# A change to a kernel

A Trainium2 kernel in raw Bass. Each change is traced through the code before it is run; then its result is given, and at the end why.

## The inputs

The reference program's inputs, by name, type and shape:

~~~text
L0_attn_h_t: float32 [8, 1024, 256]
L0_attn_W_DQ: float32 [256, 32]
L0_attn_b_DQ: float32 [32]
L0_attn_W_UQ: float32 [32, 1024]
L0_attn_b_UQ: float32 [1024]
L0_attn_W_DKV: float32 [256, 32]
L0_attn_b_DKV: float32 [32]
L0_attn_W_UK: float32 [32, 1024]
L0_attn_b_UK: float32 [1024]
L0_attn_W_UV: float32 [32, 1024]
L0_attn_b_UV: float32 [1024]
L0_attn_W_QR: float32 [32, 256]
L0_attn_b_QR: float32 [256]
L0_attn_W_KR: float32 [256, 32]
L0_attn_b_KR: float32 [32]
L0_attn_W_O: float32 [1024, 256]
L0_attn_b_O: float32 [256]
L0_ffn_g_info: float32 [12, 2, 256]
L0_ffn_W_qkv: float32 [256, 768]
L0_ffn_W_proj: float32 [256, 256]
L0_ffn_b_proj: float32 [256]
~~~

## The kernel

This version passes the check below. Parts that the changes do not touch are left out, as marked.

~~~python
import concourse.bass as bass
from concourse import mybir
from contextlib import ExitStack
F32 = mybir.dt.float32
F32R = mybir.dt.float32r
ALU = mybir.AluOpType
ACT = mybir.ActivationFunctionType
AX = mybir.AxisListType
B, S, D = 8, 1024, 256
HA, CA, DK = 8, 32, 128
HB, DB, REG = 16, 16, 5
P = 128
NC = S // P
HALF = S // 2
KD = D // P
QA_, QB_ = HA // 4, HB // 4
GA, GB = 2 * QA_, 2 * QB_
GROUPS = GA + GB
BIG = float(2.0 ** 60)
SCALE_A = float((DK + CA) ** -0.5)
SCALE_B = float(DB ** -0.5)
EPS = 1e-5
PART_K, PART_Q = (0, 0, 1), (0, 1, 0)
A_DIMS = 3 * CA
A_MAX_ROWS = A_DIMS + 2
A_ROWS = A_MAX_ROWS + 2 * HA
B_DIMS = 3 * DB
B_MAX_ROWS = B_DIMS + 2
B_ROWS = B_MAX_ROWS + 2
STEPS_A, STEPS_B = GA * NC, GB * NC
STEPS = STEPS_A + STEPS_B
# ... lines 32 to 38 stand in the diff
PACK = QB_ // 2
ROOT_OPS = 5
def max_units(kind, g):
    return [("m" + kind, g, a, c, kh, e) for c in range(4) for a in range(2) for kh in range(2) for e in range(2)]
def heads_of(kind, g):
    return (g // 2, g % 2) if kind == "a" else (g % QB_, g // QB_)
def pass_batch(b):
    more = b + 1 < B
# ... lines 47 to 66 stand in the diff
    for g in range(GA):
        units = max_units("a", g)
        extra += units[:2] + ([("fa", "a", g - 1)] if g else []) + units[2:]
    pairs = [extra[i:i + 2] for i in range(0, len(extra), 2)]
    out = [("t", 0, 0), ("t", 0, 1)]
    for b in range(B):
        jobs = pass_batch(b)
        if b >= 2:
            n = len(pairs) // (B - 2)
            mine = pairs[(b - 2) * n:(b - 1) * n] if b + 1 < B else pairs[(b - 2) * n:]
            for i in reversed(range(len(mine))):
                at = 3 + i * (len(jobs) - 4) // len(mine)
                jobs[at:at] = mine[i]
        out += jobs
    return out + [("fa", "a", GA - 1)]
def place(s, at, kind, nxt):
    units = max_units(kind, nxt)
    for i in range(NC):
        step, (u0, u1, u2, u3) = s[at + i], units[4 * i:4 * i + 4]
        if len(s) == STEPS_B and at + i < 2:
            step[1] += [u0]
            step[2] = [u1] + step[2]
# ... lines 89 to 115 left out
    for c, at in enumerate((45, 47, 53, 55)):
# ... lines 117 to 131 left out
        for c, at in enumerate((12, 13, 14, 15)):
# ... lines 133 to 142 left out
        of = 3 if three is not None and k >= three and not RV_AT <= k < RV_AT + NC else 2
        out += [(j, of) for part in step for j in part if j[0] != "rv" or j[1] == 0]
    return out
def index(jobs, used=(0, 0, 0, 0)):
    used, at, turn = list(used), {}, 0
    for j, of in jobs:
        bank = 2 if j[0] == "rv" else turn % of
        at[j] = bank, used[bank]
        used[bank] += 1
        turn = turn if j[0] == "rv" else bank + 1
    return at, tuple(used)
# ... lines 154 to 157 left out
PASS = pass_jobs()
# ... lines 159 to 167 left out
AT_TAIL, _ = index([(j, 2) for j in TAIL], U_LAST)
class Spot:
    def __init__(self, at, b=None):
        (self.bank, self.fixed), self.b = at, b
    def before(self):
# ... lines 173 to 183 left out
class Tally:
    def __init__(self, eng, sem):
        self.eng, self.sem, self.base, self.n = eng, sem, 0, 0
    def link(self, ins):
        self.n += 1
        ins.then_inc(self.sem, 1)
    def settle(self):
        self.eng.wait_ge(self.sem, self.base + self.n)
# ... lines 192 to 195 left out
def program(nc, ctx, io, out):
# ... lines 197 to 203 left out
        return nc.dram_tensor(name, shape, F32, kind="Internal").ap()
# ... lines 205 to 210 left out
    ones_d = dram("ones_d", [64 - B_MAX_ROWS, S])
# ... lines 212 to 217 left out
    with nc.sbuf_tensor("early", [P, 12288], F32) as early_:
        early = early_[:, :]
    KB = sb("KB", [P, QB_ * 2, S], F32R)
    QB = sb("QB", [P, QB_ * 2, S], F32R)
# ... lines 222 to 228 left out
    XR = sb("XR", [P, NC // 2, D])
    OA = sb("OA", [P, QA_, S])
    OB = sb("OB", [P, PACK, S])
    OS = sb("OS", [P, HALF])
# ... lines 233 to 270 left out
    Lp = take(HA * 97).rearrange("p (h c) -> p h c", h=HA)
    Rp = take(HA * 33).rearrange("p (h c) -> p h c", h=HA)
    KRp = take(HA * 33).rearrange("p (h c) -> p h c", h=HA)
    sel = take(97)
    Wuv = take(HA * CA).rearrange("p (h c) -> p h c", h=HA)
    Wo = take(HA * D).rearrange("p (h c) -> p h c", h=HA)
    buv = take(HA)
    buvb = take(HA * P).rearrange("p (h c) -> p h c", h=HA)
# ... lines 279 to 287 left out
    NH = B * NC * HB
    n2, dots, root, newton = [take(NH) for _ in range(4)]
    lnb = take(112)
    simT, small = take(B * NC), take(64)
    stats = lnb[:, 0:48].rearrange("p (c s) -> p c s", c=NC)
    mv = [lnb[:, 48 + 16 * i:64 + 16 * i].rearrange("p (c s) -> p c s", c=NC) for i in range(2)]
    rstd = [lnb[:, 80 + 8 * i:88 + 8 * i] for i in range(2)]
    var, tiny = lnb[:, 96:104], lnb[:, 104:112]
    xin, xn = [t[:, :, :, :].rearrange("p i j c -> p (i j c)").rearrange("p (b c d) -> p b c d", b=2, c=NC)
# ... lines 297 to 301 left out
    Sg = [pb(f"S{i}", 2 * HALF) for i in range(2)]
    O = pb("O", HALF)
    M = [pb(f"M{i}", HALF) for i in range(3)]
# ... lines 305 to 309 left out
    w_in = sem("w_in")
    ident_in = sem("ident_in")
    const_ready = sem("const_ready")
    sel_in = sem("sel_in")
    filled = sem("filled")
    setup_pe = sem("setup_pe")
    setup_dve = sem("setup_dve")
    x_in = [sem(f"x_in{f}") for f in range(2)]
    inv_done = sem("inv_done")
    xn_done = sem("xn_done")
    t_done = sem("t_done")
    xt_ready = sem("xt_ready")
# ... lines 322 to 325 left out
    st_out = [sem(f"st_out{i}") for i in range(RING)]
    va_out = [sem(f"va_out{i}") for i in range(2)]
    vb_out = sem("vb_out")
# ... lines 329 to 331 left out
    ones_in = sem("ones_in")
    root_in = sem("root_in")
    root_out = sem("root_out")
# ... lines 335 to 359 left out
    sha_in = sem("sha_in")
# ... lines 361 to 363 left out
    ld_b = [sem(f"ld_b{q}") for q in range(QB_)]
# ... lines 365 to 368 left out
    cos_out = sem("cos_out")
# ... lines 370 to 373 left out
    N_W = 16 * 16
    N_FILL = 7
    NUSE = len(STORES) // RING
    LD_C, LD_A, LD_B, LD_Z = 4 * 16, 3 * 16, 16 * 16, 6 * 16
    def wait_apart(eng, what, count):
        eng.wait_ge(what, count)
        eng.sem_inc(passed, 1)
# ... lines 381 to 390 left out
    def _(sp):
        def ld(dst, src):
            sp.dma_start(dst, src).then_inc(w_in, 16)
        def load_x(b):
            for f in range(2):
                sp.dma_start(xin[:, b % 2, 4 * f:4 * f + 4, :],
                             io["x"][b, f * HALF:(f + 1) * HALF, :].rearrange("(c p) d -> p c d", p=P)
                             ).then_inc(x_in[b % 2], 16)
# ... lines 399 to 424 left out
        sp.dma_start(ones_d, one_row[0:64 - B_MAX_ROWS, :]).then_inc(ones_out, 16)
        def store(b, name):
            buf, base = ring_of(b, name)
            dst = {"cq": cq_d, "kb": kb_d, "kt": kt_d, "qk": qk_d}[name[:2]][b]
            if name[:2] in ("kt", "qk"):
                dst = dst[int(name[2])]
            sp.dma_start(dst.rearrange("t p s -> p t s"), ring[buf][0:store_rows(name)]).then_inc(st_out[buf], 16)
        def stored(b, name):
            buf, base = ring_of(b, name)
            wait_apart(sp, st_out[buf], base + 16)
        def load_c(n):
            for i, part in enumerate(PART_Q):
                sp.dma_start(QA[CA * i:CA * i + CA].bitcast(F32), cq_d[n, part]).then_inc(ld_c, 16)
        def load_kb(n):
            sp.dma_start(KA[A_DIMS:A_MAX_ROWS].bitcast(F32), kb_d[n]).then_inc(ld_c, 16)
        def load_va(n):
            sp.dma_start(VA[:, :, :], va_d[n].rearrange("p (c i) -> p c i", c=NC)).then_inc(ld_va, 16)
        def load_vb(n):
            sp.dma_start(VB[:, :, :, :].rearrange("p c h d -> p (c h d)"), vb_d[n]).then_inc(ld_vb, 16)
        def load_a(n, q):
# ... lines 445 to 460 stand in the diff
            q, hf = heads_of(kind, g)
            cols = slice(hf * HALF, (hf + 1) * HALF)
            wait_apart(sp, m_free[spot.bank], spot.upto())
            sp.dma_start(sh_d[slot].rearrange("w p i -> p w i"), sh[:, :, :]).then_inc(sh_out, 16)
            wait_apart(sp, sh_out, at * 16 + 16)
            if kind == "a":
                row = A_MAX_ROWS + 8 * q
                sp.dma_start(QA[row:row + 8, cols].bitcast(F32),
                             sh_d[slot].rearrange("w (h c) i -> (w h) (c i)", h=4)).then_inc(sha_in, 16)
            else:
                src = sh_d[slot].rearrange("w (e a c) i -> e w a (c i)", e=2, a=2)
                for e in range(2):
                    rows = slice(64 * e + B_MAX_ROWS, 64 * e + B_ROWS)
                    sp.dma_start(QB[rows, 2 * q:2 * q + 2, cols].bitcast(F32), src[e]).then_inc(shb_in, 16)
        def dens(n, kind, g):
            at = n * GROUPS + (g if kind == "a" else GA + g)
            slot = g % 2
            q, hf = heads_of(kind, g)
            cols = slice(hf * HALF, (hf + 1) * HALF)
            if kind == "a":
                wait_apart(sp, dn_free, n * GA + (g + 1))
# ... lines 482 to 511 left out
        def freed(b, q):
            wait_apart(sp, e_done, b * (2 * STEPS) + 2 * (STEPS_A + NC * (QB_ + q + 1)))
        def load_z(b):
# ... lines 515 to 517 left out
            for e in range(2):
                lo = 64 * e
                dst = Zb[:, :, 8 * e:8 * e + 8].bitcast(F32)
                src = QB[:, :, 0:8].bitcast(F32)
                sp.dma_start(dst[lo:lo + B_DIMS], src[lo:lo + B_DIMS]).then_inc(z_in, 16)
                for w in range(2):
                    to, of = lo + B_DIMS + w, lo + B_DIMS + 1 - w
                    sp.dma_start(dst[to:to + 1], src[of:of + 1]).then_inc(z_in, 16)
        def passing(j):
            kind = j[0]
            if kind == "x":
                wait_apart(sp, xn_done, 2 * (j[1] - 2) + 2)
                load_x(j[1])
            elif kind == "first":
                wait_apart(sp, sel_in, 2 * HA * 16)
                wait_apart(sp, zeros_in, 2 * 16)
                wait_apart(sp, ones_out, 16)
                for name in ("cq", "kt0", "kb", "kt1"):
                    stored(0, name)
                load_c(0)
# ... lines 538 to 543 stand in the diff
            elif kind in STORES and j[2] == 1:
                spot = pass_spot(j)
                wait_apart(sp, m_free[spot.bank], spot.upto())
                store(j[1], kind)
            elif kind == "va":
                b, spot = j[1], pass_spot(j)
                wait_apart(sp, m_free[spot.bank], spot.upto())
                sp.dma_start(va_d[b], VAs[:, b % 2, :]).then_inc(va_out[b % 2], 16)
            elif kind == "v" and j[2] == NC - 1:
                spot = pass_spot(j)
                wait_apart(sp, m_free[spot.bank], spot.upto())
                sp.dma_start(vb_d[j[1]], VB[:, :, :, :].rearrange("p c h d -> p (c h d)")).then_inc(vb_out, 16)
            elif kind == "fa":
                if j[2]:
                    wait_apart(sp, sha_in, j[2] * 16)
                shift(0, "a", j[2], pass_spot(j))
        prime(sp, out_done)
        for j in PASS:
            passing(j)
        def masks_out():
            for f in range(2):
                spot = pass_spot(("mt", f))
                wait_apart(sp, m_free[spot.bank], spot.upto())
# ... lines 567 to 575 stand in the diff
                if before and g == 0:
                    load_residual(b, 1)
# ... lines 578 to 593 stand in the diff
                if g:
                    dens(n, "a", g - 1)
                elif before:
                    dens(b, "b", GB - 1)
                if before:
                    if g == 0:
                        freed(b, 3)
                        load_b(n, 3)
                        wait_apart(sp, pv_done, b * STEPS + STEPS)
                        load_vb(n)
                    if g == 2:
                        store_out(b, 1, [a_spot(n, b, ("po", c)) for c in range(4, NC)])
                if g == 3:
                    load_z(n)
                if g:
# ... lines 609 to 614 stand in the diff
                if g + 1 < GB:
                    shift(b, "b", g + 1, b_spot(b, last, ("fa", "b", g + 1)))
                elif not last:
                    shift(n, "a", 0, b_spot(b, last, ("fa", "a", 0)))
                if g:
                    dens(b, "b", g - 1)
                else:
                    dens(b, "a", GA - 1)
                if g == 0:
                    load_residual(b, 0)
                if not last:
                    if g == 1:
# ... lines 627 to 630 left out
                        load_va(n)
# ... lines 632 to 654 left out
    def _(pool):
        nc.gpsimd.memset(ident[:, :], 0.0).then_inc(ident_in, 1)
        pool.wait_ge(ident_in, 1)
        nc.gpsimd.affine_select(out=ident[:, :], in_=ident[:, :], compare_op=ALU.not_equal, fill=1.0, base=0,
                                pattern=[[-1, P]], channel_multiplier=1).then_inc(const_ready, 1)
        fills = [(one_row[:, :], 1.0), (zero[:, :], 0.0), (KA[96:P].bitcast(F32), 0.0), (latT[96:97, :], 1.0),
                 (ones32[:, :], 1.0), (VB[:, :, :, :], 1.0), (QA[96:P, :].bitcast(F32), 1.0)]
        pool.wait_ge(const_ready, 1)
# ... lines 663 to 665 left out
        def normalise(b):
            i = b % 2
            pool.wait_ge(inv_done, b + 1)
            if b >= 2:
                pool.wait_ge(t_done, 2 * (b - 2) + 2)
            for f in range(2):
                for c in range(4 * f, 4 * f + 4):
                    last = nc.gpsimd.tensor_scalar(xn[:, i, c, :], xin[:, i, c, :], mv[i][:, c, 0:1], rstd[i][:, c:c + 1],
                                                   ALU.subtract, ALU.mult)
                last.then_inc(xn_done, 1)
        def split_cq(b):
# ... lines 677 to 679 left out
            buf, base = ring_of(b, "cq")
            if base:
                pool.wait_ge(st_out[buf], base)
            hi, lo = ring[buf][0:CA, 0, :], ring[buf][0:CA, 1, :]
# ... lines 684 to 696 stand in the diff
        def add_pair(n, i):
            k = 2 * i + 1
            if n or i:
                wait_apart(pool, dn_done, n * PAIRS + i)
            wait_apart(pool, e_done, n * (2 * STEPS) + (2 * k + 2))
            nc.gpsimd.tensor_tensor(SUM[:, :, :], probs(k - 1), probs(k), ALU.add).then_inc(summed, 1)
        def residual(b, f):
            part = XR[:, :, :]
            wait_apart(pool, xr_in, b * 32 + f * 16 + 16)
            nc.gpsimd.tensor_tensor(part, part, cst[:, :].unsqueeze(1).to_broadcast([P, 4, D]), ALU.add
                                    ).then_inc(xr_ready, 1)
        def scale(n, kind, g):
            at = n * GROUPS + (g if kind == "a" else GA + g)
            slot = g % 2
            q, hf = heads_of(kind, g)
            cols = slice(hf * HALF, (hf + 1) * HALF)
            wait_apart(pool, rb_in[slot], n * (GROUPS * 8) + ((g if kind == "a" else GA + g) // 2 * 16 + 16))
            wait_apart(pool, o_free, at + 1)
            if kind == "b" and q % 2:
                part, dst = OS[:, :], OB[:, q // 2, cols]
                nc.gpsimd.tensor_tensor(part, part, RB[:, slot, :], ALU.mult).then_inc(scaled, 1)
                wait_apart(pool, scaled, n * 4 + (g // 2 + 1))
                wait_apart(pool, o_done, n * GROUPS + (GA + g))
                nc.gpsimd.tensor_tensor(dst, dst, part, ALU.add).then_inc(o_done, 1)
            else:
                dst = OA[:, q, cols] if kind == "a" else OB[:, q // 2, cols]
                nc.gpsimd.tensor_tensor(dst, dst, RB[:, slot, :], ALU.mult).then_inc(o_done, 1)
        def a_steps(n, b, before):
            for i in range(PAIRS):
# ... lines 726 to 734 left out
                if not before and i == 6:
                    pool.wait_ge(st_out[3], NUSE * B * 16)
                    nc.gpsimd.memset(Z[:, :].bitcast(F32), 0.0).then_inc(z_clear, 1)
        def b_steps(b, last):
            n = b + 1
            residual(b, 0)
            for g in range(GB):
                if g < 2:
                    scale(b, "a", GA - 2 + g)
# ... lines 744 to 749 left out
        b_steps(B - 1, True)
        residual(B - 1, 1)
        scale(B - 1, "b", GB - 2)
# ... lines 753 to 760 stand in the diff
                _, b, f = j
                act.wait_ge(t_done, 2 * b + f + 1)
# ... lines 763 to 769 stand in the diff
                act.wait_ge(sim_done, 2 * j[1] + 4)
                nc.scalar.activation(root[:, cols], n2[:, cols], ACT.Sqrt).then_inc(cos_out, 1)
            elif kind == "q":
# ... lines 773 to 777 left out
                nc.scalar.activation(sq[c // 4][:, c % 4, :], M4[spot.bank][:, 0:D], ACT.Square)
                at = b * (NC * HB) + HB * c
                nc.scalar.activation(dots[:, at:at + HB], M4[spot.bank][:, D:D + HB], ACT.Copy
                                     ).then_inc(m_free[spot.bank], 1)
            elif kind in STORES and kind != "cq":
                _, b, hf = j
                spot, rows = pass_spot(j), store_rows(kind)
                buf, base = ring_of(b, kind)
                if hf == 0 and base:
                    act.wait_ge(st_out[buf], base)
                act.wait_ge(m_full[spot.bank], spot.upto())
                nc.scalar.activation(ring[buf][0:rows, 0, hf * HALF:(hf + 1) * HALF].bitcast(F32R),
                                     M4[spot.bank][0:rows, :], ACT.Copy).then_inc(hi_done, 1)
            elif kind == "v":
# ... lines 792 to 795 left out
                elif c == 0:
                    act.wait_ge(vb_out, b * 16)
                act.wait_ge(m_full[spot.bank], spot.upto())
                nc.scalar.activation(values_of(c), M4[spot.bank][:, 0:D].rearrange("p (h w d) -> p h w d", w=2, h=HB // 2),
                                     ACT.Copy).then_inc(m_free[spot.bank], 1)
            elif kind == "va":
                b, spot = j[1], pass_spot(j)
                if b >= 2:
                    act.wait_ge(va_out[b % 2], b // 2 * 16)
# ... lines 805 to 811 stand in the diff
            if step >= 4:
                act.wait_ge(pv_done, step - 3)
                if 4 <= k < STEPS_A + 4:
                    act.wait_ge(summed, n * PAIRS + ((k - 4) // 2 + 1))
            for pair in range(2):
                act.wait_ge(s_full, n * (2 * STEPS) + (2 * k + pair + 1))
                nc.scalar.activation(probs(k)[:, 2 * pair:2 * pair + 2, :],
                                     Sg[pair][:, :].rearrange("p (j s) -> p j s", j=2), ACT.Exp,
                                     scale=SCALE_A if kind == "a" else SCALE_B).then_inc(e_done, 1)
        def take_out(n, kind, g):
            at = GA + g if kind == "b" else g
            q, hf = heads_of(kind, g)
            cols = slice(hf * HALF, (hf + 1) * HALF)
            act.wait_ge(pv_done, n * STEPS + NC * (at + 1))
            if kind == "a":
                nc.scalar.activation(OA[:, q, cols], O[:, :], ACT.Copy).then_inc(o_free, 1)
# ... lines 828 to 831 left out
            else:
                nc.scalar.activation(OB[:, q // 2, cols], O[:, :], ACT.Copy).then_inc(o_free, 1)
# ... lines 834 to 873 left out
            a_steps(b + 1, b, True)
        b_steps(B - 1, True)
        take_out(B - 1, "b", GB - 1)
# ... lines 877 to 898 stand in the diff
                _, b, f = j
                pe.wait_ge(xn_done, 2 * b + f + 1)
                if b:
                    pe.wait_ge(xt_ready, 2 * (b - 1) + f + 1)
                for k in range(KD):
                    for c in range(4):
                        done = nc.tensor.transpose(Sg[f][:, HALF * k + P * c:HALF * k + P * (c + 1)],
                                                   xn[:, b % 2, 4 * f + c, P * k:P * (k + 1)], ident[:, :])
# ... lines 907 to 911 left out
            if kind in ("ma", "fa", "mt"):
                job(j, spot, 0, None)
                return
            if spot.fixed:
                pe.wait_ge(m_free[spot.bank], spot.before())
            m, b = M4[spot.bank], j[1]
            if kind in ("lat", "qk0", "qk1", "qk2", "qk3"):
                hf = j[2]
                if kind == "lat":
                    pe.wait_ge(xt_ready, 2 * b + hf + 1)
                    if b and hf == 0:
                        pe.wait_ge(cq_split, b)
                    w, rows = Wlat, 96
                else:
                    w, rows = Wqkv[:, :, P * int(kind[2]):P * int(kind[2]) + P], P
# ... lines 927 to 948 left out
        def job(j, spot, n, b, last_batch=False):
# ... lines 950 to 952 left out
            elif spot.bank == 2 and spot.fixed in (R0[2], R1[2]):
                pe.wait_ge(dn_free, b * GA + GA)
            elif not (spot.b is None and spot.fixed == 0):
                pe.wait_ge(m_free[spot.bank], spot.before())
            m = M4[spot.bank]
            if kind in ("ma", "mb"):
# ... lines 959 to 969 left out
                else:
                    if fresh:
                        pe.wait_ge(ld_b[q], n * LD_B + LD_B)
                    rows = slice(64 * e, 64 * e + B_MAX_ROWS)
                    done = mm(m[:, :], QB[rows, 2 * q + a, at:at + P], KB[rows, 2 * q + a, keys],
                              start=True, stop=True)
            elif kind == "fa":
                pe.wait_ge(nm_ready, n * GROUPS + ((j[2] if j[1] == "a" else GA + j[2]) + 1))
# ... lines 978 to 1006 left out
            elif kind == "po":
# ... lines 1008 to 1012 left out
                for q in range(QA_):
                    mm(m[:, 0:D], OA[:, q, at:at + P], NA[:, q, :], start=(q == 0), stop=False)
                for q in range(PACK):
                    done = mm(m[:, 0:D], OB[:, q, at:at + P], Wp[:, q, :], start=False, stop=(q == PACK - 1))
            done.then_inc(m_full[spot.bank], 1)
        def scores(n, k, kind, pair):
            g, c = k // NC, k % NC
            q, hf = heads_of(kind, g)
            qs, ks = slice(hf * HALF, (hf + 1) * HALF), slice(c * P, (c + 1) * P)
            step = k if kind == "a" else STEPS_A + k
            if c == 0 and pair == 0:
                if kind == "a":
                    pe.wait_ge(sha_in, n * (GA * 16) + (g + 1) * 16)
                else:
                    pe.wait_ge(shb_in, n * (GB * 32) + (g + 1) * 32)
            if not (n == 0 and step == 0):
                pe.wait_ge(e_done, n * (2 * STEPS) + (2 * step + pair - 1))
            for e in ((0, 1) if kind == "a" or pair == 0 else (1, 0)):
                to = Sg[pair][:, e * HALF:(e + 1) * HALF]
                if kind == "a":
                    last = mm(to, KA[0:A_ROWS, 4 * q + 2 * pair + e, ks], QA[0:A_ROWS, qs], start=True, stop=True)
                else:
                    rows = slice(64 * e, 64 * e + B_ROWS)
                    last = mm(to, KB[rows, 2 * q + pair, ks], QB[rows, 2 * q + pair, qs], start=True, stop=True)
            last.then_inc(s_full, 1)
        def values(n, k, kind):
# ... lines 1039 to 1050 left out
            for jj in range(4):
                lhs = VA[:, c, :] if kind == "a" else of_v(c, 4 * q + jj)
                last = mm(O[32 * jj:32 * jj + 32, :], lhs, probs(step)[:, jj, :], start=(c == 0), stop=(c == NC - 1),
                          skip_group_check=True)
            last.then_inc(pv_done, 1)
        def denominators(n, b, i):
            g, c = i // 4, i % 4
            if c == 0:
                if g == 0 and b is not None:
# ... lines 1060 to 1062 left out
                else:
                    pe.wait_ge(dn_free, n * GA + g)
            pe.wait_ge(summed, n * PAIRS + (i + 1))
            for jj in range(4):
                last = mm(DN[32 * jj:32 * jj + 32, :], ones32[:, :], SUM[:, jj, :],
                          start=(c == 0), stop=(c == 3), skip_group_check=True)
            last.then_inc(dn_done, 1)
# ... lines 1070 to 1076 stand in the diff
            def some(k, part):
                for j in slots[k][part]:
                    job(j, a_spot(n, b, j), b if j[0] == "po" else n, b)
            for k in range(STEPS_A):
# ... lines 1081 to 1087 left out
                elif before:
# ... lines 1089 to 1121 left out
    def _(dve):
        v = nc.vector
        own = Tally(dve, chain)
        def inverse(y, x, t, ready=None):
            for link in (lambda: v.reciprocal(y, y),
                         lambda: v.tensor_tensor(t, y, y, ALU.mult),
                         lambda: v.tensor_tensor(t, t, x, ALU.mult),
                         lambda: v.tensor_scalar(t, t, -0.5, 1.5, ALU.mult, ALU.add)):
                own.link(link())
                own.settle()
            last = v.tensor_tensor(y, y, t, ALU.mult)
            if ready is None:
                own.link(last)
# ... lines 1135 to 1147 stand in the diff
        own.link(v.tensor_tensor(g_sq.rearrange("p (h d) -> p h d", d=DB), g_bc.rearrange("p (h d) -> p h d", d=DB),
                                 small[:, 32:48].unsqueeze(2).to_broadcast([P, HB, DB]), ALU.mult))
        own.settle()
        for k in range(KD):
            wq = Wqkv[:, k, 0:2 * D].rearrange("p (g s c) -> p g s c", g=QB_, s=2)[:, :, 0, :]
            own.link(v.tensor_copy(wq_x[:, k, 0:D].rearrange("p (g c) -> p g c", g=QB_), wq))
            own.settle()
            own.link(v.tensor_tensor(g_bc, wq_x[:, k, 0:D], g_sq, ALU.mult))
            own.settle()
            own.link(v.tensor_reduce(wq_x[:, k, D:D + HB], g_bc.rearrange("p (h d) -> p h d", d=DB), AX.X, ALU.add))
            own.settle()
        v.tensor_tensor(bo, bo, bp, ALU.add).then_inc(setup_dve, 1)
        dve.wait_ge(setup_pe, 1)
        g = Sg[0][0:97, 0:HALF].rearrange("p (h c) -> p h c", h=HA)
        own.link(v.tensor_copy(Gk[:, :, :], g[:, :, 0:CA]))
        own.link(v.tensor_copy(Gb[:, :].unsqueeze(2), g[:, :, CA:CA + 1]))
        dve.wait_ge(setup_pe, 2)
        for q in range(QA_):
            own.link(v.tensor_copy(NA[:, q, :], M[1 + q][:, 0:D]))
# ... lines 1167 to 1195 stand in the diff
            own.settle()
            own.link(v.tensor_reduce(small[:, 0:1], simT[:, :], AX.X, ALU.max))
            v.tensor_reduce(small[:, 1:2], simT[:, :], AX.X, ALU.min, negate=True).then_inc(ext_ready, 1)
        def draw_masks():
            dve.wait_ge(ext_all, 1)
            own.link(v.tensor_scalar(small[:, 10:11], small[:, 9:10], -1.0, None, ALU.mult))
            own.link(v.tensor_tensor(small[:, 11:12], small[:, 8:9], small[:, 9:10], ALU.add))
            own.settle()
            own.link(v.reciprocal(small[:, 12:13], small[:, 11:12]))
            own.settle()
            own.link(v.tensor_scalar(simT[:, :], simT[:, :], small[:, 10:11], small[:, 12:13], ALU.subtract, ALU.mult))
            own.settle()
            own.link(v.tensor_scalar(masks[:, 0, 0, :], simT[:, :], 0.9, None, ALU.is_gt))
            own.settle()
            pos = masks[:, 0, 0, :]
            own.link(v.tensor_scalar(masks[:, 0, 1, :], pos, -1.0, 1.0, ALU.mult, ALU.add))
            own.link(v.tensor_scalar(masks[:, 1, 0, :], pos, BIG, -BIG, ALU.mult, ALU.add))
            own.link(v.tensor_scalar(masks[:, 1, 1, :], pos, -BIG, None, ALU.mult))
            own.settle()
            for s, w, val in ((0, 0, 0.0), (0, 1, 0.0), (1, 0, 0.0), (1, 1, -BIG)):
                own.link(v.memset(masks[0:REG, s, w, :].rearrange("p (b c) -> p b c", b=B)[:, :, 0], val))
            own.settle()
            v.tensor_copy(small[0:1, 60:61], small[0:1, 11:12]).then_inc(mask_ready, 1)
        lows = [0]
        def passing(j):
            kind = j[0]
            if kind == "ln":
                measure(j[1])
# ... lines 1224 to 1231 stand in the diff
            elif kind in ("ma", "fa", "mt"):
                job(j, pass_spot(j), 0, None)
            elif kind == "lat":
                _, b, hf = j
                spot, cols = pass_spot(j), slice(hf * HALF, (hf + 1) * HALF)
                if b == 0 and hf == 0:
                    dve.wait_ge(filled, N_FILL)
                elif hf == 0:
                    dve.wait_ge(cq_split, b)
                dve.wait_ge(m_full[spot.bank], spot.upto())
                v.tensor_scalar(latT[0:96, cols], M4[spot.bank][0:96, :], blat[:, 0:1], None, ALU.add
                                ).then_inc(m_free[spot.bank], 1)
            elif kind in STORES and kind != "cq":
                _, b, hf = j
                spot, rows = pass_spot(j), store_rows(kind)
                buf, base = ring_of(b, kind)
                lows[0] += 1
                dve.wait_ge(hi_done, lows[0])
                cols = slice(hf * HALF, (hf + 1) * HALF)
                v.tensor_tensor(ring[buf][0:rows, 1, cols].bitcast(F32R), M4[spot.bank][0:rows, :],
                                ring[buf][0:rows, 0, cols], ALU.subtract).then_inc(m_free[spot.bank], 1)
            elif kind == "q" and j[2] % 4 == 3:
                _, b, c = j
                spot, at = pass_spot(j), b * (NC * HB) + 16 * (c - 3)
                dve.wait_ge(m_free[spot.bank], spot.upto())
                v.tensor_reduce(n2[:, at:at + 64], sq[c // 4].rearrange("p c (h d) -> p (c h) d", d=DB), AX.X, ALU.add
                                ).then_inc(sim_done, 1)
        def job(j, spot, n, b):
# ... lines 1260 to 1264 left out
            if kind in ("ma", "mb"):
                _, g, a, c, kh, e = j
                unit = 8 * a + 4 * e + c if kind == "ma" else 8 * e + 4 * a + c
                v.tensor_reduce(mx[:, g % 2, unit, kh:kh + 1], m[:, :], AX.X, ALU.max).then_inc(free, 1)
                if (a, c, kh, e) == (1, 3, 1, 1):
                    dve.wait_ge(free, spot.upto())
                    v.tensor_reduce(nmx[:, :], mx[:, g % 2], AX.X, ALU.max, negate=True).then_inc(nm_ready, 1)
            elif kind == "fa":
# ... lines 1273 to 1277 left out
                v.tensor_tensor(sh[:, 1, :].bitcast(F32R), m[0:16, 0:P], sh[:, 0, :], ALU.subtract).then_inc(free, 1)
# ... lines 1279 to 1282 left out
            elif kind == "po":
# ... lines 1284 to 1286 left out
                v.tensor_tensor(XR[:, c % 4, :], m[:, 0:D], XR[:, c % 4, :], ALU.add).then_inc(free, 1)
        def invert(n, kind, g):
            at = n * GROUPS + (g if kind == "a" else GA + g)
            wait_apart(dve, rc_in, at * 16 + 16)
            v.reciprocal(RC[:, g % 2, :], RC[:, g % 2, :]).then_inc(rc_done, 1)
        def peak(b, last):
# ... lines 1293 to 1296 left out
            v.tensor_scalar(rmx[:, 1:2], rmx[:, 0:1], -SCALE_B, None, ALU.mult).then_inc(sr_ready, 1)
        def registers(b, last, part):
            if part == 0:
                rv = b_spot(b, last, ("rv", 0))
                dve.wait_ge(m_free[rv.bank], rv.upto())
                for w in range(2):
                    own.link(v.stream_shuffle(rt1[:, :, w, :], rvs[:, :, w, :], [(1 - w) * DB + a % DB for a in range(32)]))
            elif part == 1:
                own.settle()
                own.link(v.reciprocal(rt1[:, :, :, :], rt1[:, :, :, :]))
            elif part == 2:
                own.settle()
                for w in range(2):
                    own.link(v.scalar_tensor_tensor(rt2[:, w], rvs[:, :, w, :], halves[:, w:w + 1], rt1[:, :, w, :],
                                                    ALU.mult, ALU.mult))
            else:
                own.settle()
                v.tensor_tensor(ORn[:, :, :], rt2[:, 0], rt2[:, 1], ALU.add).then_inc(or_ready, 1)
        def fix(b):
            wait_apart(dve, or_ready, b + 1)
# ... lines 1317 to 1325 stand in the diff
            for k in range(STEPS_A):
                for j in (j for part in slots[k] for j in part):
                    job(j, a_spot(n, b, j), b if j[0] == "po" else n, b)
                if k % NC == 5:
                    if k >= NC:
                        invert(n, "a", k // NC - 1)
                    elif before:
                        invert(b, "b", GB - 1)
        def b_steps(b, last):
            n = b + 1
            slots = JOBS_LAST if last else JOBS_B
            for k in range(STEPS_B):
                if k == 44:
                    fix(b)
                for j in (j for part in slots[k] for j in part):
                    own_batch = j[0] in ("mb", "rs", "rt", "rv", "po") or (j[0] == "fa" and j[1] == "b")
# ... lines 1342 to 1355 left out
        own.base, own.n = (B - 1) * per + n0, 0
# ... lines 1357 to 1360 left out
def kernel(**inputs):
# ... lines 1362 to 1365 left out
    at = {k[len("L0_attn_"):]: v for k, v in a.items() if k.startswith("L0_attn_")}
# ... lines 1367 to 1377 left out
    sel = np.zeros((CA, 97), f32)
# ... lines 1379 to 1407 left out
~~~

## The check

Each version is built for the chip and then run in the instruction-level simulator with its race detector on. The run must end, and the outputs must be finite and agree with the reference within bounds. A version can fail by a data race, a semaphore race, a deadlock, NaN or inf, wrong values, a read of memory that it has not written, or a refusal by the build. The simulator fills memory that was never written with NaN and refuses most reads of bytes that still belong to an earlier tile.

## Change 1, to the kernel above

~~~diff
--- before.py
+++ after.py
@@ -32,7 +32,8 @@
 PARTS = 4
 STORES = ("cq", "qk0", "kt0", "kb", "qk1", "kt1", "qk2", "qk3")
 RING = 4
-SILENT = ("x", "t", "ln", "root", "inv", "cq", "first", "cosroot", "cos", "draw")
+COS_PARTS = 8
+SILENT = ("x", "t", "ln", "root", "inv", "cq", "first", "cosroot", "cos", "draw", "rows")
 PRIMED = 1
 RS_AT, RT_AT, RV_AT, RX_AT = 3, 9, 12, 21
 PAIRS = STEPS_A // 2
@@ -47,20 +48,25 @@
     q = [("q", b, c) for c in range(NC)]
     s = [("x", b + 2)] if b + 2 < B else []
     s += [("lat", b, 0), ("lat", b, 1)] + ([("ln", b + 1)] if more else []) + (q[:2] if more else q)
-    s += [("root", b + 1)] if more else [("cosroot", 6), ("cos", 6)]
+    s += [("root", b + 1)] if more else [("cosroot", 6)]
     s += [("qk0", b, 0), ("qk0", b, 1), ("cq", b)]
     s += [("inv", b + 1)] if more else []
-    s += [("first",)] if b == 1 else []
+    s += [("first",)] if b == 1 else [("rows",)] if b == 3 else []
     s += [("cosroot", b - 2)] if b in (2, 4, 6) else []
     s += [("kt0", b, 0), ("kt0", b, 1)] + (q[2:4] if more else []) + [("kb", b, 0), ("kb", b, 1)]
-    s += [("cos", b - 2)] if b in (2, 4, 6) else []
     s += [("va", b), ("qk1", b, 0), ("qk1", b, 1)]
+    s += [("v", b, c) for c in range(4)]
     s += [] if more else [("draw",)]
-    s += [("v", b, c) for c in range(4)] + [("kt1", b, 0), ("kt1", b, 1)] + (q[4:6] if more else [])
+    s += [("kt1", b, 0), ("kt1", b, 1)] + (q[4:6] if more else [])
     s += [("t", b + 1, 0)] if more else []
     s += [("qk2", b, 0), ("qk2", b, 1)] + [("v", b, c) for c in range(4, NC)]
     s += [("t", b + 1, 1)] + q[6:] if more else [("mt", 0), ("mt", 1)]
     s += [("qk3", b, 0), ("qk3", b, 1)]
+    lo = {2: 0, 4: 2, 6: 4, 7: 6}.get(b)
+    if lo is not None:
+        at = s.index(("kt0", b, 0) if more else ("qk0", b, 0))
+        for part in range(COS_PARTS):
+            s.insert(at + 1 + 2 * part, ("cos", lo, part))
     return s
 def pass_jobs():
     extra = []
@@ -445,16 +451,22 @@
             for i, part in enumerate(PART_K):
                 sp.dma_start(KA[CA * i:CA * i + CA, 4 * q:4 * q + 4].bitcast(F32),
                              kt_d[n, q, part].rearrange("(h i) s -> i h s", i=CA)).then_inc(ld_a[q], 16)
-        def load_b(n, q):
+        def load_rows(n, q):
             for side, dst, parts in ((0, QB, PART_Q), (1, KB, PART_K)):
                 for e in range(2):
                     for i, part in enumerate(parts):
                         src = qk_d[n, q, part, 64 * side:64 * side + 64].rearrange("(a e d) s -> e d a s", a=2, e=2)
                         rows = slice(64 * e + DB * i, 64 * e + DB * i + DB)
                         sp.dma_start(dst[rows, 2 * q:2 * q + 2].bitcast(F32), src[e]).then_inc(ld_b[q], 16)
+        def load_masks(n, q):
+            for side, dst in ((0, QB), (1, KB)):
+                for e in range(2):
                     src = mask_rows[1 - side, :, n, :].unsqueeze(1).to_broadcast([2, 2, S])
                     rows = slice(64 * e + B_DIMS, 64 * e + B_MAX_ROWS)
                     sp.dma_start(dst[rows, 2 * q:2 * q + 2].bitcast(F32), src).then_inc(ld_b[q], 16)
+        def load_b(n, q):
+            load_rows(n, q)
+            load_masks(n, q)
         def shift(n, kind, g, spot):
             at = n * GROUPS + (g if kind == "a" else GA + g)
             slot = g % 2
@@ -538,6 +550,16 @@
                 load_a(0, 0)
                 load_kb(0)
                 load_a(0, 1)
+                wait_apart(sp, va_out[0], 16)
+                load_va(0)
+                for e in range(2):
+                    sp.dma_start(KB[64 * e + B_MAX_ROWS:64 * e + 64, :, :].bitcast(F32),
+                                 ones_d.unsqueeze(1).to_broadcast([64 - B_MAX_ROWS, 2 * QB_, S])).then_inc(ones_in, 16)
+            elif kind == "rows":
+                for name in ("qk0", "qk1"):
+                    stored(0, name)
+                for q in range(2):
+                    load_rows(0, q)
             elif kind == "cq":
                 wait_apart(sp, cq_split, j[1] + 1)
                 store(j[1], kind)
@@ -567,9 +589,6 @@
             for s in range(2):
                 sp.dma_start(mask_d[s], mask_f[:, s, :]).then_inc(mask_out, 16)
             wait_apart(sp, mask_out, 32)
-            for e in range(2):
-                sp.dma_start(KB[64 * e + B_MAX_ROWS:64 * e + 64, :, :].bitcast(F32),
-                             ones_d.unsqueeze(1).to_broadcast([64 - B_MAX_ROWS, 2 * QB_, S])).then_inc(ones_in, 16)
             wait_apart(sp, ones_in, 32)
         def a_steps(n, b, before):
             for g in range(GA):
@@ -578,16 +597,12 @@
                 if not before and g == 0:
                     for i in range(2):
                         wait_apart(sp, va_out[i], B // 2 * 16)
-                    load_va(0)
                     masks_out()
-                    load_b(0, 0)
-                    load_b(0, 1)
+                    load_masks(0, 0)
+                    load_masks(0, 1)
                     for i in range(RING):
                         wait_apart(sp, st_out[i], NUSE * B * 16)
                     load_b(0, 2)
-                    load_b(0, 3)
-                    wait_apart(sp, vb_out, B * 16)
-                    load_vb(0)
                 kind, nxt = ("a", g + 1) if g + 1 < GA else ("b", 0)
                 if before or kind == "b":
                     shift(n, kind, nxt, a_spot(n, b, ("fa", kind, nxt)))
@@ -609,6 +624,11 @@
                     recs(n, "a", g - 1)
                 elif before:
                     recs(b, "b", GB - 1)
+                if not before and g == 1:
+                    load_b(0, 3)
+                if not before and g == 2:
+                    wait_apart(sp, vb_out, B * 16)
+                    load_vb(0)
         def b_steps(b, last):
             n = b + 1
             for g in range(GB):
@@ -684,13 +704,12 @@
             nc.gpsimd.tensor_copy(hi.bitcast(F32R), latT[0:CA, :]).then_inc(cq_hi, 1)
             pool.wait_ge(cq_hi, b + 1)
             nc.gpsimd.tensor_tensor(lo.bitcast(F32R), latT[0:CA, :], hi, ALU.subtract).then_inc(cq_split, 1)
-        normalise(0)
         for j in PASS:
             if j[0] == "inv":
                 normalise(j[1])
             elif j[0] == "cq":
                 split_cq(j[1])
-            elif j[0] == "cos" and j[1] == B - 2:
+            elif j == ("cos", B - 2, COS_PARTS - 1):
                 pool.wait_ge(ext_ready, 1)
                 nc.gpsimd.partition_all_reduce(small[:, 8:10], small[:, 0:2], P, bass.bass_isa.ReduceOp.max
                                                ).then_inc(ext_all, 1)
@@ -753,8 +772,6 @@
         scale(B - 1, "b", GB - 1)
     @block.scalar
     def _(act):
-        act.wait_ge(root_in, 1)
-        nc.scalar.activation(small[:, 32:48], small[:, 16:32], ACT.Sqrt).then_inc(root_out, 1)
         def passing(j):
             kind = j[0]
             if kind == "t":
@@ -763,7 +780,7 @@
                 nc.scalar.activation(xnT[b % 2][:, :, f * HALF:(f + 1) * HALF],
                                      Sg[f][:, :].rearrange("p (k s) -> p k s", k=KD), ACT.Copy).then_inc(xt_ready, 1)
             elif kind == "root":
-                act.wait_ge(root_in, j[1] + 2)
+                act.wait_ge(root_in, j[1] + 2 if j[1] else 1)
                 nc.scalar.activation(rstd[j[1] % 2], var, ACT.Sqrt).then_inc(root_out, 1)
             elif kind == "cosroot":
                 cols = slice(j[1] * NC * HB, (j[1] + 2) * NC * HB)
@@ -805,7 +822,11 @@
                 act.wait_ge(m_full[spot.bank], spot.upto())
                 nc.scalar.activation(VAs[:, b % 2, :], M4[spot.bank][:, 0:D], ACT.Copy).then_inc(m_free[spot.bank], 1)
         passing(("root", 0))
-        for j in PASS:
+        for j in PASS[:2]:
+            passing(j)
+        act.wait_ge(root_in, 2)
+        nc.scalar.activation(small[:, 32:48], small[:, 16:32], ACT.Sqrt).then_inc(root_out, 1)
+        for j in PASS[2:]:
             passing(j)
         def exps(n, k, kind):
             step = n * STEPS + k
@@ -877,22 +898,6 @@
     @block.tensor
     def _(pe):
         mm = nc.tensor.matmul
-        pe.wait_ge(w_in, N_W)
-        pe.wait_ge(const_ready, 1)
-        for h in range(HA):
-            g = Sg[0][0:97, 64 * h:64 * h + 33]
-            mm(g, Lp[:, h, :], Rp[:, h, :], start=True, stop=False)
-            last = mm(g, sel[0:CA, :], KRp[0:CA, h, :], start=False, stop=True)
-        last.then_inc(setup_pe, 1)
-        for h in range(HA):
-            j, q = h % 4, h // 4
-            last = mm(M[1 + q][32 * j:32 * j + 32, 0:D], Wuv[:, h, :], Wo[:, h, :], start=True, stop=True)
-        last.then_inc(setup_pe, 1)
-        pe.wait_ge(setup_dve, 1)
-        for h in range(HA):
-            last = mm(M[0][:, 0:D], buvb[:, h, :], Wo[:, h, :], start=(h == 0), stop=(h == HA - 1))
-        last.then_inc(setup_pe, 1)
-        pe.wait_ge(setup_dve, 2)
         def passing(j):
             kind = j[0]
             if kind == "t":
@@ -1070,7 +1075,26 @@
         def of_batch(j, n, b):
             own = j[0] in ("mb", "rs", "rt", "rv", "po") or (j[0] == "fa" and j[1] == "b")
             return b if own else n
-        for j in PASS:
+        pe.wait_ge(const_ready, 1)
+        for j in PASS[:2]:
+            passing(j)
+        pe.wait_ge(w_in, N_W)
+        pe.wait_ge(xt_ready, 1)
+        for h in range(HA):
+            g = Sg[0][0:97, 64 * h:64 * h + 33]
+            mm(g, Lp[:, h, :], Rp[:, h, :], start=True, stop=False)
+            last = mm(g, sel[0:CA, :], KRp[0:CA, h, :], start=False, stop=True)
+        last.then_inc(setup_pe, 1)
+        for h in range(HA):
+            j, q = h % 4, h // 4
+            last = mm(M[1 + q][32 * j:32 * j + 32, 0:D], Wuv[:, h, :], Wo[:, h, :], start=True, stop=True)
+        last.then_inc(setup_pe, 1)
+        pe.wait_ge(setup_dve, 1)
+        for h in range(HA):
+            last = mm(M[0][:, 0:D], buvb[:, h, :], Wo[:, h, :], start=(h == 0), stop=(h == HA - 1))
+        last.then_inc(setup_pe, 1)
+        pe.wait_ge(setup_dve, 2)
+        for j in PASS[2:]:
             passing(j)
         def a_steps(n, b, before):
             slots = JOBS_A if before else JOBS_A0
@@ -1135,13 +1159,35 @@
                 own.settle()
             else:
                 last.then_inc(ready, 1)
+        def measure(b):
+            dve.wait_ge(x_in[b % 2], b // 2 * 32 + 32)
+            if b >= 2:
+                dve.wait_ge(xn_done, 2 * (b - 2) + 2)
+            for c in range(NC):
+                own.link(v.bn_stats(stats[:, c, :], xin[:, b % 2, c, :]))
+            own.settle()
+            for c in range(NC):
+                own.link(v.bn_aggr(mv[b % 2][:, c, :], stats[:, c, :]))
+            own.settle()
+            v.tensor_scalar(var, mv[b % 2][:, :, 1], EPS, None, ALU.add).then_inc(root_in, 1)
+        def invert_root(b):
+            dve.wait_ge(root_out, b + 2 if b else 1)
+            inverse(rstd[b % 2], var, tiny, inv_done)
+        measure(0)
+        invert_root(0)
+        dve.wait_ge(inv_done, 1)
+        for f in range(2):
+            for c in range(4 * f, 4 * f + 4):
+                last = v.tensor_scalar(xn[:, 0, c, :], xin[:, 0, c, :], mv[0][:, c, 0:1], rstd[0][:, c:c + 1],
+                                       ALU.subtract, ALU.mult)
+            last.then_inc(xn_done, 1)
         dve.wait_ge(w_in, N_W)
         own.link(v.tensor_copy(buvb, buv.unsqueeze(2).to_broadcast([P, HA, P])))
         own.settle()
         own.link(v.tensor_tensor(g_sq, g_bc, g_bc, ALU.mult))
         own.settle()
         v.tensor_reduce(small[:, 16:32], g_sq.rearrange("p (h d) -> p h d", d=DB), AX.X, ALU.add).then_inc(root_in, 1)
-        dve.wait_ge(root_out, 1)
+        dve.wait_ge(root_out, 2)
         inverse(small[:, 32:48], small[:, 16:32], small[:, 48:64])
         own.link(v.tensor_scalar(small[:, 32:48], small[:, 32:48], 1.0 / HB, None, ALU.mult))
         own.settle()
@@ -1167,29 +1213,32 @@
         dve.wait_ge(setup_pe, 3)
         dve.wait_ge(setup_dve, 1)
         v.tensor_tensor(cst[:, :], M[0][:, 0:D], bo, ALU.add).then_inc(setup_dve, 1)
-        def measure(b):
-            dve.wait_ge(x_in[b % 2], b // 2 * 32 + 32)
-            if b >= 2:
-                dve.wait_ge(xn_done, 2 * (b - 2) + 2)
-            for c in range(NC):
-                own.link(v.bn_stats(stats[:, c, :], xin[:, b % 2, c, :]))
-            own.settle()
-            for c in range(NC):
-                own.link(v.bn_aggr(mv[b % 2][:, c, :], stats[:, c, :]))
-            own.settle()
-            v.tensor_scalar(var, mv[b % 2][:, :, 1], EPS, None, ALU.add).then_inc(root_in, 1)
-        def invert_root(b):
-            dve.wait_ge(root_out, b + 2)
-            inverse(rstd[b % 2], var, tiny, inv_done)
-        def cosines(lo):
+        def cosines(lo, part):
             cols = slice(lo * NC * HB, (lo + 2) * NC * HB)
-            dve.wait_ge(cos_out, lo // 2 + 1)
-            inverse(root[:, cols], n2[:, cols], newton[:, cols])
-            own.link(v.tensor_tensor(root[:, cols], root[:, cols], dots[:, cols], ALU.mult))
-            own.settle()
-            own.link(v.tensor_reduce(simT[:, lo * NC:(lo + 2) * NC], root[:, cols].rearrange("p (c h) -> p c h", h=HB),
-                                     AX.X, ALU.add))
-            own.settle()
+            y, x, t = root[:, cols], n2[:, cols], newton[:, cols]
+            half = NC * HB
+            if part == 0:
+                dve.wait_ge(cos_out, lo // 2 + 1)
+            else:
+                own.settle()
+            if part == 0:
+                own.link(v.reciprocal(y[:, 0:half], y[:, 0:half]))
+            elif part == 1:
+                own.link(v.reciprocal(y[:, half:2 * half], y[:, half:2 * half]))
+            elif part == 2:
+                own.link(v.tensor_tensor(t, y, y, ALU.mult))
+            elif part == 3:
+                own.link(v.tensor_tensor(t, t, x, ALU.mult))
+            elif part == 4:
+                own.link(v.tensor_scalar(t, t, -0.5, 1.5, ALU.mult, ALU.add))
+            elif part == 5:
+                own.link(v.tensor_tensor(y, y, t, ALU.mult))
+            elif part == 6:
+                own.link(v.tensor_tensor(y, y, dots[:, cols], ALU.mult))
+            else:
+                own.link(v.tensor_reduce(simT[:, lo * NC:(lo + 2) * NC], y.rearrange("p (c h) -> p c h", h=HB),
+                                         AX.X, ALU.add))
+                own.settle()
         def extremes():
             sv = simT[:, :].rearrange("p (b c) -> p b c", b=B)
             own.link(v.tensor_copy(sv[0:REG, :, 0], sv[0:REG, :, 1]))
@@ -1224,8 +1273,8 @@
             elif kind == "inv":
                 invert_root(j[1])
             elif kind == "cos":
-                cosines(j[1])
-                if j[1] == B - 2:
+                cosines(j[1], j[2])
+                if j[1:] == (B - 2, COS_PARTS - 1):
                     extremes()
             elif kind == "draw":
                 draw_masks()
@@ -1317,9 +1366,7 @@
             wait_apart(dve, o_done, b * GROUPS + (GA + QB_))
             v.scalar_tensor_tensor(OB[:, :, 0:REG], OB[:, :, 0:REG], 0.5, ORn[:, :, 0:REG], ALU.mult, ALU.add
                                    ).then_inc(reg_fix, 1)
-        measure(0)
-        invert_root(0)
-        for j in PASS:
+        for j in PASS[2:]:
             passing(j)
         def a_steps(n, b, before):
             slots = JOBS_A if before else JOBS_A0
~~~

### Trace

1. The diff in order.
   - SILENT gains "rows". "cos" splits into eight parts, inserted after `kt0` for b = 2, 4, 6 and after `qk0` for b = 7. `("rows",)` enters at b = 3.
   - SP: `load_b` splits into `load_rows` (12 DMAs) and `load_masks` (4 DMAs).
   - SP at `first` (b = 1): `load_va(0)` and the ones rows of KB. SP at `rows`: QB and KB dimension rows for q = 0, 1.
   - SP: `masks_out` loses the ones. `load_b(0, 3)` moves to g = 1 and `load_vb(0)` to g = 2.
   - Pool drops `normalise(0)`; its reduction follows the last cosine part.
   - ACT swaps the two setup roots. PE runs two transposes before the setup products.
   - DVE measures and normalises batch 0 first, and `cosines` is split.

2. Setup roots. `measure(0)` raises `root_in` to 1, and ACT's `passing(("root", 0))` waits 1 and raises `root_out` to 1. `invert_root(0)` waits 1. The g_sq reduction makes `root_in` 2, ACT makes `root_out` 2, and DVE waits 2. Batch 1 uses 3 and 3, since `j[1] + 2` is 3. One engine raises each semaphore in its order, so the counts close.

3. Does DVE's batch 0 normalisation read settled data? mv follows `own.settle()`. rstd is ordered by `dve.wait_ge(inv_done, 1)`. Each f group raises `xn_done`, reaching 2. Batch 1 on Pool then reaches 4, and PE waits 2b+f+1. `load_x(2)` waits 2. This closes.

4. PE. `PASS[:2]` is t(0,0), t(0,1) in Sg[0], Sg[1]. The products then write Sg[0], after `pe.wait_ge(xt_ready, 1)` has covered ACT's read of Sg[0]. DVE reads Sg[0] after `setup_pe` 1, and PE waits `setup_dve` 2 before `PASS[2:]`. M[0], M[1] and M[2] are untouched by transposes. No cycle exists: DVE produces xn before waiting for `setup_pe`, and ACT evacuates the transposes before waiting `root_in` 2.

5. Cosine parts. For b = 2 the order is cosroot, kt0 0, part 0, kt0 1, part 1, q2, part 2, q3, part 3, kb0, part 4, kb1, part 5, va, part 6, qk1 0, part 7. Part 0 waits `cos_out`; parts 1 to 7 settle first. Parts 0 and 1 take the 128-column halves of 256 columns, and parts 2 to 5 are the old Newton step. Eight parts end with a settle before `extremes`. For b = 7, part 7 falls after `va`, before the v jobs and `draw`, and Pool's reduction sits at the same part. `draw_masks` waits `ext_all` 1. This closes.

6. Load counts. `load_rows` gives 2·2·3 = 12 DMAs and `load_masks` 4, together 16, matching `LD_B = 16*16`. For q = 0, 1 both calls occur once for n = 0. Dimension rows are 0..47 and 64..111, mask rows 48, 49 and 112, 113, ones rows 50..63 and 114..127. They are disjoint.

7. `va_out[0]` at `first`: `va` of batch 0 was issued earlier in SP order, and batch 2's comes later, so 16 can only be batch 0's store. `ones_out` 16 is waited at `first` too. Sources are safe.

8. Destinations. Who owns the bytes of KB and QB at b = 1 and b = 3? The code says `with nc.sbuf_tensor("early", [P, 12288], F32) as early_:` keeps `early = early_[:, :]`, and KB and QB are allocated just after that block ends. KB is 4·2·1024 = 8192 words per partition and QB is the same. 12288 words are exactly KB plus the first 4096 words of QB, its q = 0, 1. Freed space given to the next tensors puts early under precisely these bytes.

9. Is anything in early still live in the pass? The lines defining `take` and placing the ring are left out, so a total has to serve. The partition offers about 208 KiB, 53248 words, by the Trainium skill's SBUF page. KB, QB and KA take 24576; the two tiles behind xin and xn 8192; OA and OB 4096; XR 1024; OS 512; SUM 2048; QA 1024; RB 1024; VB roughly 3000 to 4000. About 5000 words are left for the rest.
   Live pass data are ring 4·2048 = 8192, xnT 4096, n2, dots, root and newton 4·1024 = 4096, Wqkv 1536, latT 1024, sq 2048, one_row 1024: about 22000. Setup takes (Lp 776, Rp and KRp 528, Wo 2048, buvb 1024 and others) add about 4700. Outside early, reusable space is QB's upper half 4096, OA and OB 4096, SUM 2048, XR, OS and RB 2560, plus about 5000, some 17800. The live data do not fit there, so some must sit in early.

10. Do the new DMAs meet it? The ones DMA at b = 1 writes `KB[64 * e + B_MAX_ROWS:64 * e + 64, :, :]`, every KB column, hence early words 0..8191 on partitions 50..63 and 114..127. `load_rows(0, 0)` and `load_rows(0, 1)` write QB words 0..4095, hence early 8192..12287, on partitions 0..47 and 64..111. Every early column is hit. Weights, xnT and the norm arrays are 128 partitions wide, so row ranges do not spare them.

11. Is there a wait for their readers? `first` waits `sel_in`, `zeros_in`, `ones_out`, four stores and `va_out[0]`. `rows` waits only qk0 and qk1 of batch 0. Nothing waits for PE's last weight read or DVE's last cosine. The old code wrote these bytes in `a_steps(0)`, after the `mt` banks were freed and so after the pass projections. The moved block lost that ordering.

12. Remaining places. `load_b(0, 3)` at g = 1 follows the four `st_out` waits at g = 0. `load_vb(0)` keeps its `vb_out` wait. Both precede the B phase.

13. Weighing: semaphore counts and arithmetic close. The riskiest access is the early write into KB and QB under memory sized exactly as early, with no wait on readers. The placement rests on a space total rather than a printed line, so some doubt stays. The forecast is an unordered DMA write against engine accesses of pass data, reported as a data race before wrong values.

Verdict before the run: it fails with a data race (chance of passing: 35 in 100).

### Result

The version failed with a data race.

~~~text
RaceCondition: Single-core race (core 0)
WRITE(KB) without proper synchronization with prior op READ(early) which is PE instruction #147, but this WRITE is only synchronized with PE instructions through #142. The current op is SDMA packets on HWDGE queue of SP (qSPDynamicHW) engines 0,1,2,3,4,5,6,7,8,9,10,11,12,13 (#66 on engine 0).
Prior Instruction I-10282 :  PE Matmult wait:S[m_free2]>=10 out=[dt.float32@M2_set:[[512, 128], [1, 272]]] in=[dt.float32@early_set+5761:[[12288, 128], [1, 272]], dt.float32@OA_set+384:[[2048, 128], [1, 128]]] start_tensor_calc=True stop_tensor_calc=False tile_size=(128, 128) tile_position=(0, 0) 
Current Instruction I-165 :  SP DMACopy out=[dt.float32@KB_set+409600:[[8192, 14], [1024, 8], [1, 1024]]] in=[dt.float32@ones_d_set:[[1024, 14], [0, 8], [1, 1024]]] queue=qSPDynamicHW mode=Copy oob_is_err=True cce_op=AluOpType.bypass single_packet=False ant_dge_precooked=True  update:S[ones_in]+=16
~~~

## Trying a fix

Steps 10 and 11 found this: `I-165`, the ones store from partition 50 (409600 / 8192), hits `early` while PE #147 reads at 5761, ordered only through #142. Repair: the ones and, likely equally exposed, `rows` loads must follow the pass, in `masks_out` and `a_steps`.

~~~diff
--- before.py
+++ after.py
@@ -34,5 +34,5 @@
 RING = 4
 COS_PARTS = 8
-SILENT = ("x", "t", "ln", "root", "inv", "cq", "first", "cosroot", "cos", "draw", "rows")
+SILENT = ("x", "t", "ln", "root", "inv", "cq", "first", "cosroot", "cos", "draw")
 PRIMED = 1
 RS_AT, RT_AT, RV_AT, RX_AT = 3, 9, 12, 21
@@ -52,5 +52,5 @@
     s += [("qk0", b, 0), ("qk0", b, 1), ("cq", b)]
     s += [("inv", b + 1)] if more else []
-    s += [("first",)] if b == 1 else [("rows",)] if b == 3 else []
+    s += [("first",)] if b == 1 else []
     s += [("cosroot", b - 2)] if b in (2, 4, 6) else []
     s += [("kt0", b, 0), ("kt0", b, 1)] + (q[2:4] if more else []) + [("kb", b, 0), ("kb", b, 1)]
@@ -553,12 +553,4 @@
                 wait_apart(sp, va_out[0], 16)
                 load_va(0)
-                for e in range(2):
-                    sp.dma_start(KB[64 * e + B_MAX_ROWS:64 * e + 64, :, :].bitcast(F32),
-                                 ones_d.unsqueeze(1).to_broadcast([64 - B_MAX_ROWS, 2 * QB_, S])).then_inc(ones_in, 16)
-            elif kind == "rows":
-                for name in ("qk0", "qk1"):
-                    stored(0, name)
-                for q in range(2):
-                    load_rows(0, q)
             elif kind == "cq":
                 wait_apart(sp, cq_split, j[1] + 1)
@@ -590,4 +582,7 @@
                 sp.dma_start(mask_d[s], mask_f[:, s, :]).then_inc(mask_out, 16)
             wait_apart(sp, mask_out, 32)
+            for e in range(2):
+                sp.dma_start(KB[64 * e + B_MAX_ROWS:64 * e + 64, :, :].bitcast(F32),
+                             ones_d.unsqueeze(1).to_broadcast([64 - B_MAX_ROWS, 2 * QB_, S])).then_inc(ones_in, 16)
             wait_apart(sp, ones_in, 32)
         def a_steps(n, b, before):
@@ -599,6 +594,6 @@
                         wait_apart(sp, va_out[i], B // 2 * 16)
                     masks_out()
-                    load_masks(0, 0)
-                    load_masks(0, 1)
+                    load_b(0, 0)
+                    load_b(0, 1)
                     for i in range(RING):
                         wait_apart(sp, st_out[i], NUSE * B * 16)
~~~

SP reaches `a_steps` only after the waits of the last pass jobs, so every early write into `KB` and `QB` again follows the readers. The counts stay 32 for `ones_in` and 16 DMAs for each `ld_b`. The early `VA` load, the split cosines and the reordered setup remain; one of them may still hide a fault, and dropping `rows` shifts the interleaving at b = 3 slightly. A pass is more likely than not. Chance of passing: 72 in 100.

The patched version failed with a data race.

~~~text
RaceCondition: Single-core race (core 0)
READ(QA) without proper synchronization with prior op WRITE(QA) that updates sha_in to 64, but this READ only waited on sha_in >= 32. The prior op is SDMA packets on HWDGE queue of SP (qSPDynamicHW) engines 0,1,2,3,4,5,6,7 (#149 on engine 0).
Prior Instruction I-414 :  SP DMACopy out=[dt.float32@QA_set+109056:[[1024, 8], [1, 512]]] in=[dt.float32@sh_d_set+4096:[[512, 8], [1, 512]]] queue=qSPDynamicHW mode=Copy oob_is_err=True cce_op=AluOpType.bypass single_packet=False ant_dge_precooked=True  update:S[sha_in]+=16
Current Instruction I-11502 :  PE Matmult wait:S[e_done]>=15 out=[dt.float32@S0_set:[[1024, 128], [1, 512]]] in=[dt.float32r@QA_set+512:[[1024, 114], [1, 512]], dt.float32r@KA_set:[[8192, 114], [1, 128]]] start_tensor_calc=True stop_tensor_calc=True tile_size=(128, 128) tile_position=(0, 0) 
~~~

### A second try, on top of the first

The first fault is gone; its patch held, and a second one that it hid now shows. `I-414` is `shift(0, "a", 3)`: 109056 = 106·1024 + 512, so row 98 + 8 of the second half, raising `sha_in` to 64. PE's `I-11502` is batch 0, group 1: it reads `QA[0:A_ROWS, qs]`, 114 rows from column 512, hence rows 106 to 113 too, after a wait for (1 + 1)·16 = 32. Formerly `load_va(0)` followed that shift on SP; its strongly ordered increments, waited for before the values, likely supplied the ordering. Moving `load_va(0)` to `first` removed it. A repair must make PE wait for all four batch 0 shifts. The wait in `scores` does so and keeps the early load; group 0 gains the same cover.

~~~diff
--- before.py
+++ after.py
@@ -1023,5 +1023,5 @@
             if c == 0 and pair == 0:
                 if kind == "a":
-                    pe.wait_ge(sha_in, n * (GA * 16) + (g + 1) * 16)
+                    pe.wait_ge(sha_in, n * (GA * 16) + (g + 1) * 16 if n else GA * 16)
                 else:
                     pe.wait_ge(shb_in, n * (GB * 32) + (g + 1) * 32)
~~~

All four batch 0 shifts are issued in `PASS`, whose list ends with `("fa", "a", GA - 1)`, and PE does its part of them before `a_steps`, so a wait for 64 can be met without a cycle. Batch 1's first increment comes much later, after PE work that follows the wait. Later batches keep their counts. The remaining risk is another order that the moved `load_va(0)`, `load_b(0, 3)` or `load_vb(0)` used to give by chance. Chance of passing: 77 in 100.

The patched version passed the check.

The run confirms that the two patches together remove both reported races; the patched version was not run on a chip. The `sha_in` wait cures the second; group 0 waits for 64, though its columns need only 48. The early ones store and the `rows` prefetch are given up, and no run tested `rows` alone. What `load_va(0)` formerly ordered was guessed, because PE's wait for it is left out.

## Why change 1 failed

A write into reused bytes must follow the last use of the tensor that held them; this comes from the first message and the code. Before the change, SP's whole `PASS` loop, with its `m_free` waits, protected the ones store.

The first fault would harm a chip. `q` jobs run through b = 7, so later ones would likely read 1.0 in place of weights, whatever the timing (not run).

The second fault's rule is that a matmul must be ordered before or after every write of bytes it reads, including those in rows of another head group. Later batches still wait for only `(g + 1) * 16` of their own shifts, so groups 0 and 1 there do not count the other head group's shift. Whether the second race would change a value on a chip is not shown, because the lines that set KA's rows 98 to 113 after the fill are left out. For a DMA's write and a read on another engine, as here, a wait on the write's own semaphore for a count below the write's does not by itself order the read after it; another wait must. By the Trainium skill's DMA page, a semaphore increment lands after every earlier write from its own DMA engine, so a wait for the full count of a later DMA on the same queue that uses all of the same engines can stand in for the missing one.

The trace in hindsight. The forecast was right. Steps 8, 10 and 11 decided it: KB over `early`, and no wait for readers.

Step 9 is false at "About 5000 words are left". Its listed tiles total 42496, and with VB at 3000 to 4000 the remainder of 53248 is 6752 to 7752. Its comparison still holds.

Step 11 gives a false reason at "after the `mt` banks were freed and so after the pass projections". The order held, but the two `qk3` jobs follow `mt`, and it is SP's `qk3` store wait that covers them.

Step 9 rested on the left-out `take` lines and guessed sizes; the first message settles the overlap of KB with `early`. The `load_rows` overlap was not reported, and the patched version loads those rows after the pass.

Step 7 checked only the sources of the moved `load_va(0)`, not what its old place ordered, which is likely how the trace missed the second race.

To carry over. When a load into a buffer is moved earlier, check which released tensor occupied those bytes, and find a wait that covers that tensor's last use rather than only the load's source. Check also which other writes a wait on the load used to cover in its old place.
